# A change to a kernel

A Trainium2 kernel in raw Bass. Each change is traced through the code before it is run; then its result is given, and at the end why.

## The inputs

From the reference program:

~~~python
kernel_name = 'mk_conv_preact_d2_conv_nhwc512_r4_a4fb91'
~~~

The reference program's inputs, by name, type and shape:

~~~text
x: float32 [8, 56, 56, 128]
L0_conv_W_u: float32 [256, 128]
L0_conv_b_u: float32 [256]
L0_conv_W_v: float32 [256, 128]
L0_conv_b_v: float32 [256]
L0_conv_W_o: float32 [128, 256]
L0_conv_b_o: float32 [128]
L0_conv_rpe_in_w: float32 [128, 2]
L0_conv_rpe_in_b: float32 [128]
L0_conv_rpe_h_w: float32 [3, 128, 128]
L0_conv_rpe_h_b: float32 [3, 128]
L0_conv_rpe_out_w: float32 [256, 128]
L0_conv_rpe_out_b: float32 [256]
L1_conv_Wq: float32 [128, 128]
L1_conv_Wk: float32 [128, 128]
L1_conv_Wv: float32 [128, 128]
L1_conv_conv_w: float32 [128, 128, 1, 1]
L1_conv_proj_w: float32 [128, 128]
L1_conv_proj_b: float32 [128]
~~~

## The kernel

This version passes the check below. Parts that the changes do not touch are left out, as marked.

~~~python
from contextlib import ExitStack
import concourse.bass as bass
from concourse import mybir
BATCH, SIDE, CH = 8, 56, 128
TOK = SIDE * SIDE
EXP = 2 * CH
GROUP_CH = 4
TAPS = 2 * SIDE - 1
NFFT = 2 * SIDE
NF = NFFT // 2 + 1
HEADS, HD = 8, 16
TT = 112
TPC = 4
COLS = TT * TPC
NCH = TOK // COLS
RC = 4 * TAPS
NRC = TAPS * NFFT // RC
CC = 8
NCC = EXP // CC
PADW = 64
HK = 96
QKM = 2 * HD + 1
# ... lines 23 to 27 left out
def bcast(ap, axis, n):
    shape = list(ap.shape)
    shape.insert(axis, n)
    return ap.unsqueeze(axis).to_broadcast(shape)
def strided(ap, at, dims):
    return bass.AP(ap.tensor, ap.offset + at, [list(ap.ap[0])] + [list(d) for d in dims])
class Net:
    pass
def scratch(nc, t):
    def dram(name, shape):
        return nc.dram_tensor(name, shape, F32, kind="Internal").ap()
    t.XR = dram("x_rms", (BATCH, CH, TOK))
    t.V = dram("conv_in", (BATCH, SIDE, EXP, PADW))
    t.S = dram("shortcut", (BATCH, CH, TOK))
    t.G = dram("taps", (EXP, TAPS, NFFT))
    t.Y = dram("conv_out", (BATCH, EXP, TOK))
    t.X1 = dram("x_mid", (BATCH, CH, TOK))
    t.XN = dram("x_mid_normed", (BATCH, CH, TOK))
# ... lines 46 to 48 left out
WU, WV, WO, RH, RO, WQ, WK, WVV, PW = 0, 2, 4, 6, 9, 11, 12, 13, 14
def load_weights(nc, t, k):
    with ExitStack() as ctx:
        raw = ctx.enter_context(nc.sbuf_tensor("w_raw", [128, WEIGHT_TILES, 128], F32))
        ps = [ctx.enter_context(nc.psum_tensor(f"w_ps{n}", [128, 512], F32)) for n in range(4)]
# ... lines 54 to 59 left out
        rows = [
# ... lines 61 to 63 left out
            (RH, 3, t.L0_conv_rpe_h_w.rearrange("a p c -> p a c")),
            (RO, 2, t.L0_conv_rpe_out_w.rearrange("(a p) c -> p a c", p=128)),
# ... lines 66 to 68 left out
        biases = [
# ... lines 70 to 72 left out
            (5, 3, t.L0_conv_rpe_h_b.rearrange("a p -> p a")),
            (8, 2, t.L0_conv_rpe_out_b.rearrange("(a p) -> p a", p=128)),
        ]
        consts_in = [(k.ident[:], t.c_ident), (k.avg[:], t.c_avg), (k.fwd_h[:], t.c_fwd_h),
                     (k.fwd_w[:], t.c_fwd_w), (k.tap_p[:], t.c_tap_p), (k.tap_q[:], t.c_tap_q),
                     (k.inv_w[:], t.c_inv_w), (k.inv_h[:], t.c_inv_h), (k.same4[:], t.c_same4), (k.same8[:], t.c_same8),
                     (k.rpe_in[0:2, :], t.L0_conv_rpe_in_w.rearrange("o i -> i o")),
                     (k.rpe_in[2:3, :], t.L0_conv_rpe_in_b.rearrange("(a o) -> a o", a=1)),
                     (k.proj_b[:], t.L1_conv_proj_b.rearrange("(a o) -> a o", a=1).to_broadcast([128, CH]))]
        @block.sync
        def _(sp):
            for at, n, src in rows:
                dst = raw[:, at:at + n, :] if n > 1 else raw[:, at, :]
                sp.dma_start(dst, src).then_inc(loaded, 16)
        @block.scalar
        def _(act):
            for at, n, src in biases:
                act.dma_start(k.bias[:, at:at + n], src, allow_slow_non_contiguous=True).then_inc(consts, 16)
            for dst, src in consts_in:
                act.dma_start(dst, src, allow_slow_non_contiguous=True).then_inc(consts, 16)
            act.wait_ge(consts, 16 * (len(biases) + len(consts_in)))
            act.wait_ge(loaded, 16 * len(rows))
        @block.vector
        def _(dve):
            dve.memset(k.ones[:], 1.0).then_inc(filled, 1)
# ... lines 98 to 104 left out
            dve.tensor_scalar(k.w[:, WVV, :].rearrange("p (d h) -> p d h", h=HEADS), ps[3][:, 128:256].rearrange("p (h d) -> p d h", h=HEADS),
                              2.0, None, ALU.mult).then_inc(copied, 1)
# ... lines 107 to 109 left out
        def _(pe):
            pe.wait_ge(loaded, 16 * len(rows))
            pe.wait_ge(consts, 16 * (len(biases) + len(consts_in)))
            for n in range(4):
                lo, hi = 4 * n, min(4 * n + 4, WEIGHT_TILES)
                for m in range(lo, hi):
                    last = pe.transpose(ps[n][:, 128 * (m - lo):128 * (m - lo) + 128], raw[:, m, :], k.ident[:])
                last.then_inc(turned, 1)
class GroupStats:
    def __init__(self, ctx, nc, name):
        def sb(n, shape):
            return ctx.enter_context(nc.sbuf_tensor(f"{name}_{n}", shape, F32))
        def sem(n):
            return ctx.enter_context(nc.semaphore(f"{name}_{n}"))
# ... lines 124 to 130 left out
        self.scale = sb("scale", [128, 1])
        self.shift = sb("shift", [128, 1])
        self.ps = ctx.enter_context(nc.psum_tensor(f"{name}_ps", [128, 512], F32))
# ... lines 134 to 137 left out
    def on_vector(self, dve, b):
        dve.wait_ge(self.s_parts, (b + 1) * NCH)
        dve.sem_inc(self.s_seen, 1)
# ... lines 141 to 146 left out
        dve.tensor_tensor(self.dev2[:], self.dev[:], self.dev[:], ALU.mult).then_inc(self.s_dev2, 1)
        dve.wait_ge(self.s_dev_ps, b + 1)
        dve.tensor_tensor(self.var[:], self.ps[:, 2:3], self.gm[:, 1:2], ALU.add).then_inc(self.s_var, 1)
        dve.wait_ge(self.s_var, b + 1)
        dve.tensor_scalar(self.var[:], self.var[:], 1e-5, None, ALU.add).then_inc(self.s_var_eps, 1)
        dve.wait_ge(self.s_std, b + 1)
        dve.reciprocal(self.scale[:], self.std[:]).then_inc(self.s_scale, 1)
        dve.wait_ge(self.s_scale, b + 1)
        dve.tensor_scalar(self.shift[:], self.gm[:, 0:1], self.scale[:, 0:1], -1.0, ALU.mult, ALU.mult).then_inc(self.s_shift, 1)
# ... lines 156 to 161 left out
    def on_scalar(self, act, b):
        act.wait_ge(self.s_var_eps, b + 1)
        act.activation(self.std[:], self.var[:], ACT.Sqrt).then_inc(self.s_std, 1)
def project_in(nc, t, k):
    with ExitStack() as ctx:
        def sb(n, shape):
            return ctx.enter_context(nc.sbuf_tensor(n, shape, F32))
        def psum(n):
            return ctx.enter_context(nc.psum_tensor(n, [128, 512], F32))
        def sem(n):
            return ctx.enter_context(nc.semaphore(n))
        x_in = [sb(f"x_in{n}", [TT, NCH * TPC, CH]) for n in range(2)]
        xT, xg, xr, short = ([sb(f"{n}{m}", [128, TOK]) for m in range(2)] for n in ("xT", "xg", "xr", "short"))
        sq = [sb(f"x_sq{n}", [128, COLS]) for n in range(2)]
        rt, rt_eps, rinv = sb("rt", [TT, NCH * TPC]), sb("rt_eps", [TT, NCH * TPC]), sb("rinv", [TT, NCH * TPC])
# ... lines 177 to 179 left out
        ps_ss = psum("ps_sumsq")
        ps_t, ps_bc, ps_v = ([psum(f"{n}{m}") for m in range(2)] for n in ("ps_turn", "ps_bcast", "ps_v"))
# ... lines 182 to 188 left out
        def cols(c):
            return slice(c * COLS, (c + 1) * COLS)
        def images(eng, body):
# ... lines 192 to 195 left out
            with eng.Fori(0, BATCH // 2 - 1) as i:
# ... lines 197 to 201 left out
        def _(sp):
            with sp.Fori(0, BATCH // 2) as i:
                for a in range(2):
                    b = i * 2 + a
                    sp.wait_ge(x_turned, b * NCH + NCH)
                    src = t.x_rows[bass.ds(b * TOK, TOK), :]
                    sp.dma_start(x_in[a][:], src.rearrange("(a p) c -> p a c", p=TT)).then_inc(x_loaded[a], 16)
# ... lines 209 to 213 left out
        def _(pe):
            pe.sem_inc(x_turned, 2 * NCH)
            pe.sem_inc(ss_ready, 2)
            def body(b, a, turn, norm, project):
                if turn:
                    pe.wait_ge(x_loaded[a], (b + 2 - a) * 8 + 16)
                for c in range(NCH + 1):
                    if c < NCH and project:
                        pe.wait_ge(rinv_ready, b + 1)
                        for m in range(TPC):
                            last = pe.transpose(ps_bc[c % 2][:, m * TT:(m + 1) * TT], rinv[:, c * TPC + m:c * TPC + m + 1].to_broadcast([TT, 128]),
                                                k.ident[0:TT, 0:TT])
                        last.then_inc(bc_ready, 1)
                    if c < NCH and turn:
                        pe.wait_ge(x_copied, (b + 2) * NCH + c + 1)
                        for m in range(TPC):
                            last = pe.transpose(ps_t[(a * NCH + c) % 2][:, m * TT:(m + 1) * TT], x_in[a][:, c * TPC + m, :], k.ident[0:TT, 0:TT])
                        last.then_inc(x_turned, 1)
                    if c and norm:
                        pe.wait_ge(sq_ready, (b + 1) * NCH + c)
                        for m in range(TPC):
                            last = pe.matmul(ps_ss[0:TT, (c - 1) * TPC + m:(c - 1) * TPC + m + 1], sq[(c - 1) % 2][:, m * TT:(m + 1) * TT], k.ones[:, 0:1],
                                             start=True, stop=True)
                        last.then_inc(ss_ready, 1)
# ... lines 238 to 246 left out
        def _(act):
            act.sem_inc(x_copied, 2)
            act.sem_inc(v_ready, 2)
            for n in range(2):
                act.sem_inc(v_stored[n], 32)
                act.sem_inc(xr_stored[n], 16)
                act.sem_inc(short_stored[n], 16)
            act.wait_ge(v_cleared, 2)
            def body(b, a, turn, norm, project):
                def silu(c):
                    n = (a * NCH + c) % 2
                    act.wait_ge(v_stored[n], (b - a) * (NCH * 16) + ((a * NCH + c) // 2 + 1) * 32)
                    for h in range(2):
                        act.wait_ge(v_ps_ready, (b * NCH + c) * 2 + h + 1)
                        act.activation(v_sb[n][:, h, :, 0:SIDE], ps_v[h][:, 0:COLS].rearrange("p (r w) -> p r w", w=SIDE), ACT.Silu,
                                       bias=k.bias[:, 2 + h:3 + h]).then_inc(v_ready, 1)
                def store(c):
                    n = (a * NCH + c) % 2
                    act.wait_ge(v_ready, (b * NCH + c) * 2 + 4)
                    for h in range(2):
                        dst = t.V[bass.ds(b, 1), c * ROWS:(c + 1) * ROWS, h * 128:(h + 1) * 128, :]
                        act.dma_start(dst.rearrange("b r c w -> c (b r) w"), v_sb[n][:, h]).then_inc(v_stored[n], 16)
                if turn:
                    act.wait_ge(copies_read, b + 3)
                for c in range(NCH + 2):
                    if c > 1 and project:
                        silu(c - 2)
                    if c < NCH and turn:
                        act.wait_ge(x_turned, (b + 4) * NCH + c + 1)
                        act.activation(xT[a][:, cols(c)], ps_t[(a * NCH + c) % 2][:, 0:COLS], ACT.Copy).then_inc(x_copied, 1)
                    if c < NCH and norm:
                        act.wait_ge(xg_ready, (b + 1) * NCH + c + 1)
                        act.wait_ge(ss_ready, (b + 1) * NCH + c + 1)
                        act.activation(sq[c % 2][:], xg[1 - a][:, cols(c)], ACT.Square).then_inc(sq_ready, 1)
                    if c > 1 and project:
                        store(c - 2)
                if turn:
                    gs.on_scalar(act, b + 2)
                if norm:
                    act.wait_ge(ss_ready, (b + 2) * NCH + 2)
                    act.activation(rt[:], ps_ss[0:TT, 0:NCH * TPC], ACT.Sqrt, scale=1.0 / CH).then_inc(rt_ready, 1)
                    act.wait_ge(short_ready, (b + 2) * NCH)
                    act.dma_start(t.S[bass.ds(b + 1, 1)].rearrange("b p t -> (b p) t"), short[1 - a][:]).then_inc(short_stored[1 - a], 16)
                if project:
                    act.wait_ge(xr_ready, b * NCH + NCH + 1)
                    act.dma_start(t.XR[bass.ds(b, 1)].rearrange("b p t -> (b p) t"), xr[a][:]).then_inc(xr_stored[a], 16)
            images(act, body)
            for n in range(2):
                act.wait_ge(xr_stored[n], 16 * (BATCH // 2 + 1))
                act.wait_ge(short_stored[n], 16 * (BATCH // 2 + 1))
                act.wait_ge(v_stored[n], 32 * (BATCH * NCH // 2 + 1))
        @block.vector
        def _(dve):
            dve.sem_inc(copies_read, 2)
            dve.sem_inc(xr_ready, 1)
            def body(b, a, turn, norm, project):
                if norm:
                    dve.wait_ge(short_stored[1 - a], (b - a) * 8 + 16 + 16 * a)
                    if project:
                        dve.wait_ge(xr_ready, b * NCH + 1)
                if project:
                    dve.wait_ge(xr_stored[a], (b - a) * 8 + 16)
                for c in range(NCH + 1):
                    if c and project:
                        dve.wait_ge(bc_ready, b * NCH + c)
                        dve.tensor_tensor(xr[a][:, cols(c - 1)], xg[a][:, cols(c - 1)], ps_bc[(c - 1) % 2][:, 0:COLS], ALU.mult).then_inc(xr_ready, 1)
                    if c < NCH and norm:
                        dve.tensor_scalar(xg[1 - a][:, cols(c)], xT[1 - a][:, cols(c)], gs.scale[:, 0:1], gs.shift[:, 0:1], ALU.mult, ALU.add)\
                           .then_inc(xg_ready, 1)
                    if c and turn:
                        dve.wait_ge(x_copied, (b + 2) * NCH + c + 2)
                        dve.bn_stats(gs.parts[:, c - 1, :], xT[a][:, cols(c - 1)]).then_inc(gs.s_parts, 1)
                    if c < NCH and norm:
                        dve.wait_ge(xg_ready, (b + 1) * NCH + c + 1)
                        dve.scalar_tensor_tensor(out=short[1 - a][:, cols(c)], in0=xT[1 - a][:, cols(c)], scalar=k.bias[:, 4:5],
                                                 in1=xg[1 - a][:, cols(c)], op0=ALU.add, op1=ALU.add).then_inc(short_ready, 1)
                if norm:
                    dve.wait_ge(short_ready, (b + 2) * NCH)
                    dve.sem_inc(copies_read, 1)
                if turn:
                    gs.on_vector(dve, b + 2)
                if norm:
                    dve.wait_ge(rt_ready, b + 2)
                    dve.tensor_scalar(rt_eps[:], rt[:], 1e-8, None, ALU.add).then_inc(eps_ready, 1)
                    dve.wait_ge(eps_ready, b + 2)
                    dve.reciprocal(rinv[:], rt_eps[:]).then_inc(rinv_ready, 1)
                    dve.wait_ge(rinv_ready, b + 2)
            images(dve, body)
def make_taps(nc, t, k):
    with ExitStack() as ctx:
        def sb(n, shape):
            return ctx.enter_context(nc.sbuf_tensor(n, shape, F32))
        def psum(n):
            return ctx.enter_context(nc.psum_tensor(n, [128, 512], F32))
        def sem(n):
            return ctx.enter_context(nc.semaphore(n))
# ... lines 343 to 480 stand in the diff
        def sb(n, shape):
            return ctx.enter_context(nc.sbuf_tensor(n, shape, F32))
        def psum(n):
            return ctx.enter_context(nc.psum_tensor(n, [128, 512], F32))
        def sem(n):
            return ctx.enter_context(nc.semaphore(n))
        g_in = sb("g_in", [TAPS, CC, TAPS])
        g_half = sb("g_half", [TAPS, 2, CC, NF])
        spec = [sb(f"spec{n}", [NFFT, 2, PC]) for n in range(2)]
        v_in = [sb(f"v_in{n}", [HK, CC * PADW]) for n in range(2)]
        x_half = [sb(f"x_half{n}", [120, CC // 2, 2, NF]) for n in range(2)]
        terms = sb("terms", [NFFT, 4, PC])
        prod = [sb(f"prod{n}", [NFFT, 2, PC]) for n in range(2)]
        q_half = sb("q_half", [2 * NF, CC // 2, 2, SIDE])
        y_sb = [sb(f"y_sb{n}", [2 * SIDE, CC // 2, SIDE]) for n in range(2)]
        ps_g, ps_x, ps_q, ps_y = psum("ps_g"), psum("ps_x"), psum("ps_q"), psum("ps_y")
        ps_z = [[psum(f"ps_z{m}{n}") for n in range(2)] for m in range(2)]
        cleared = sem("bufs_cleared")
        g_loaded, g_ps, g_read, spec_read = sem("g_loaded"), sem("g_ps"), sem("g_read"), sem("spec_read")
        v_loaded = [sem(f"v_loaded{n}") for n in range(2)]
        x_ps, x_half_r, z_ps, terms_r, prod_r, q_ps, q_r = (sem(n) for n in ("x_ps", "x_half_r", "z_ps", "terms_r", "prod_r", "q_ps", "q_r"))
        y_ps, y_r = sem("y_ps"), sem("y_r")
        y_stored = [sem(f"y_stored{n}") for n in range(2)]
        block = ctx.enter_context(nc.Block())
        def chunks(eng, body):
            with eng.Fori(0, NCC // 2 - 1) as i:
                for a in range(2):
                    body(i * 2 + a, a)
            for a in range(2):
                body(NCC - 2 + a, a)
        def inside(c, b=0):
            return not isinstance(c, int) or c * BATCH + b < NCC * BATCH
        @block.sync
        def _(sp):
            def load_taps(c):
                sp.dma_start(g_in[:], t.G[bass.ds(c * CC, CC), :, 0:TAPS].rearrange("c p q -> p c q")).then_inc(g_loaded, 16)
            load_taps(0)
            sp.wait_ge(cleared, 2)
            def body(c, a):
                for b in range(BATCH):
                    sp.wait_ge(x_ps, c * BATCH + b + 1)
                    sp.dma_start(v_in[b % 2][0:SIDE, :], t.V[b, :, bass.ds(c * CC, CC), :].rearrange("h c w -> h (c w)")).then_inc(v_loaded[b % 2], 16)
                    if b == 2 and inside(c + 1):
                        sp.wait_ge(g_ps, c * 4 + 2)
                        load_taps(c + 1)
            chunks(sp, body)
        @block.gpsimd
        def _(pool):
            for n in range(2):
# ... lines 530 to 533 left out
        def _(pe):
            pe.sem_inc(x_ps, 2)
            def taps(c, part):
                if not isinstance(c, int) or c or part:
# ... lines 538 to 540 left out
                if part < 2:
                    for x in range(4):
                        last = pe.matmul(ps_g[0:TAPS, x * 2 * NF:(x + 1) * 2 * NF], g_in[:, 4 * part + x, :], k.tap_p[:], start=True, stop=True)
                else:
                    for ri in range(2):
                        last = pe.matmul(ps_g[0:NFFT, 0:PC], k.tap_q[:, 2 * (part - 2) + ri, :],
                                         g_half[:, ri].rearrange("p c f -> p (c f)"), start=(ri == 0), stop=(ri == 1))
                last.then_inc(g_ps, 1)
            def image_h(n, b):
                pe.wait_ge(v_loaded[b % 2], (n - b) * 8 + (b // 2 + 1) * 16)
                pe.wait_ge(x_half_r, n + 1)
                for c in range(CC // 2):
                    last = pe.matmul(ps_x[0:120, c * 2 * NF:(c + 1) * 2 * NF], v_in[b % 2][:, c * 2 * PADW:c * 2 * PADW + 120], k.fwd_h[:],
                                     start=True, stop=True)
                last.then_inc(x_ps, 1)
            def image_w(n, b):
                pe.wait_ge(x_half_r, n + 2)
                pe.wait_ge(terms_r, n + 1)
                for x in range(2):
                    last = pe.matmul(ps_z[b % 2][x][0:NFFT, 0:PC], k.fwd_w[:, x, :], x_half[b % 2][:].rearrange("p c a f -> p (c a f)"), start=True, stop=True)
                last.then_inc(z_ps, 1)
            def back_w(n, b):
                pe.wait_ge(prod_r, n * 2 + 4)
                for c in range(CC // 2):
                    for x in range(2):
                        last = pe.matmul(ps_q[0:2 * NF, c * NFFT:(c + 1) * NFFT], prod[b % 2][:, x, c * 2 * NF:(c + 1) * 2 * NF],
                                         k.inv_w[:, x, :], start=(x == 0), stop=(x == 1))
                last.then_inc(q_ps, 1)
            def back_h(n):
                pe.wait_ge(q_r, n + 1)
                pe.wait_ge(y_r, n + 1)
                for x in range(2):
                    last = pe.matmul(ps_y[0:2 * SIDE, 0:CC // 2 * SIDE], k.inv_h[:, x, :], q_half[:, :, x, :],
                                     start=(x == 0), stop=(x == 1))
                last.then_inc(y_ps, 1)
            for part in range(4):
                taps(0, part)
# ... lines 578 to 582 left out
            def body(c, a):
                for b in range(BATCH):
# ... lines 585 to 591 left out
                    if b < 4 and inside(c + 1):
                        taps(c + 1, b)
            chunks(pe, body)
        @block.scalar
        def _(act):
            act.sem_inc(x_half_r, 1)
            for n in range(2):
                act.sem_inc(y_stored[n], 32)
            def copy_x(n, b):
                act.wait_ge(x_ps, n + 3)
                for a, lo in ((0, 0), (1, 64)):
                    for x, to in ((0, 0), (1, 64)):
                        src = ps_x[lo:lo + SIDE, 0:PC].rearrange("p (c x f) -> p c x f", x=2, f=NF)[:, :, x]
                        last = act.activation(x_half[b % 2][to:to + SIDE, :, a], src, ACT.Copy)
                last.then_inc(x_half_r, 1)
            def copy_taps(c, a, part):
                act.wait_ge(g_ps, c * 4 + part + 1)
                if part < 2:
                    act.activation(g_half[:, :, 4 * part:4 * part + 4, :].rearrange("p r c f -> p c r f"),
                                   ps_g[0:TAPS, 0:PC].rearrange("p (c r f) -> p c r f", r=2, f=NF), ACT.Copy).then_inc(g_read, 1)
# ... lines 612 to 614 left out
            def store(c, b):
                act.wait_ge(y_r, c * BATCH + b + 2)
                dst = t.Y[b, bass.ds(c * CC, CC), :].rearrange("(c a) (h w) -> a h c w", a=2, w=SIDE)
                for x in range(2):
                    act.dma_start(dst[x], y_sb[b % 2][x * SIDE:(x + 1) * SIDE]).then_inc(y_stored[b % 2], 16)
# ... lines 620 to 624 left out
            def body(c, a):
                for b in range(BATCH):
# ... lines 627 to 633 left out
                    if b:
                        store(c, b - 1)
                store(c, BATCH - 1)
# ... lines 637 to 640 left out
        def _(dve):
            dve.sem_inc(y_r, 1)
            dve.sem_inc(terms_r, 2)
            dve.sem_inc(spec_read, 2)
            dve.sem_inc(prod_r, 2)
            def multiply(n, b, a):
                dve.wait_ge(z_ps, n + 1)
                dve.wait_ge(prod_r, n * 2 + 2)
                for x, s, z in ((0, 0, 0), (1, 1, 1), (2, 0, 1), (3, 1, 0)):
                    last = dve.tensor_tensor(terms[:, x, :], spec[a][:, s, :], ps_z[b % 2][z][0:NFFT, 0:PC], ALU.mult)
                last.then_inc(terms_r, 1)
                dve.wait_ge(terms_r, n + 3)
                dve.tensor_tensor(prod[b % 2][:, 0, :], terms[:, 0, :], terms[:, 1, :], ALU.subtract).then_inc(prod_r, 1)
                dve.tensor_tensor(prod[b % 2][:, 1, :], terms[:, 2, :], terms[:, 3, :], ALU.add).then_inc(prod_r, 1)
# ... lines 655 to 660 left out
            def body(c, a):
                for b in range(BATCH):
# ... lines 663 to 665 left out
                    elif inside(c + 1):
                        dve.sem_inc(spec_read, 1)
# ... lines 668 to 671 left out
def project_out(nc, t, k):
    with ExitStack() as ctx:
        def sb(n, shape):
            return ctx.enter_context(nc.sbuf_tensor(n, shape, F32))
        def psum(n):
            return ctx.enter_context(nc.psum_tensor(n, [128, 512], F32))
        def sem(n):
            return ctx.enter_context(nc.semaphore(n))
# ... lines 680 to 688 left out
        ps_u = [psum(f"ps_u{n}") for n in range(4)]
        ps = [psum(f"ps_wo{n}") for n in range(2)]
# ... lines 691 to 696 left out
        def images(eng, body):
            with eng.Fori(0, BATCH // 2 - 1) as i:
# ... lines 699 to 702 left out
        def cols(c):
            return slice(c * COLS, (c + 1) * COLS)
        def inside(n):
            return not isinstance(n, int) or n < N
        @block.sync
        def _(sp):
            def load(b, a):
                for x, (lo, hi) in enumerate(PARTS):
                    at, part = slice(lo * COLS, hi * COLS), loaded[a * len(PARTS) + x]
                    sp.wait_ge(x1_ready, b * NCH + hi)
                    for dst, src in ((xr[a][:, at], t.XR[bass.ds(b, 1), :, at]), (s[a][:, at], t.S[bass.ds(b, 1), :, at])):
                        sp.dma_start(dst, src.rearrange("b p t -> (b p) t")).then_inc(part, 16)
                    sp.dma_start(y[a][:, :, at], t.Y[bass.ds(b, 1)].rearrange("b (a p) t -> p (b a) t", p=128)[:, :, at]).then_inc(part, 16)
            def store(b, a):
                sp.wait_ge(x1_ready, b * NCH + 3 * NCH)
                sp.dma_start(t.X1[bass.ds(b, 1)].rearrange("b p t -> (b p) t"), x1[a][:]).then_inc(x1_stored[a], 16)
                sp.wait_ge(xn_ready, b * 4 + 12)
                sp.dma_start(t.XN[bass.ds(b, 1)].rearrange("b p t -> (b p) t"), xn[:]).then_inc(xn_stored, 16)
            for a in range(2):
                load(a, a)
            with sp.Fori(1, BATCH // 2) as i:
                for a in range(2):
                    load(i * 2 + a, a)
                    store(i * 2 + a - 2, a)
            for a in range(2):
                store(BATCH - 2 + a, a)
        @block.tensor
        def _(pe):
# ... lines 731 to 738 left out
            def body(b, a):
                for c in range(NCH):
# ... lines 741 to 743 left out
                    for h in range(2):
                        last = pe.matmul(ps[m][:, 0:COLS], k.w[:, WO + h, :], z[m][:, h, :], start=(h == 0), stop=(h == 1))
                    last.then_inc(o_ps, 1)
# ... lines 747 to 753 left out
        def _(dve):
            dve.sem_inc(x1_ready, 2 * NCH)
            dve.sem_inc(z_ready, 2)
            def gated(b, at):
                n = b * NCH + at
                dve.wait_ge(u_ready, n * 2 + 6)
                dve.tensor_tensor(z[at % 2][:], u[at % 2][:], y[at // NCH % 2][:, :, cols(at % NCH)], ALU.mult).then_inc(z_ready, 1)
            def body(b, a):
                dve.wait_ge(x1_stored[a], (b - a) * 8 + 16)
                dve.wait_ge(xn_ready, b * 4 + 4)
                for c in range(NCH):
# ... lines 765 to 768 left out
                    dve.tensor_tensor(x1[a][:, cols(c)], s[a][:, cols(c)], ps[m][:, 0:COLS], ALU.add).then_inc(x1_ready, 1)
# ... lines 770 to 776 left out
        def _(pool):
            def body(b, a):
                pool.wait_ge(gs.s_shift, b + 1)
                pool.wait_ge(xn_stored, (b + 1) * 16)
                pool.sem_inc(norm_seen, 1)
                for m in range(4):
                    at = slice(m * TOK // 4, (m + 1) * TOK // 4)
                    pool.tensor_scalar(xn[:, at], x1[a][:, at], gs.scale[:, 0:1], gs.shift[:, 0:1], ALU.mult, ALU.add).then_inc(xn_ready, 1)
            images(pool, body)
        @block.scalar
        def _(act):
            act.sem_inc(u_ready, 4)
            act.sem_inc(xn_ready, 8)
            act.sem_inc(xn_stored, 16)
            for m in range(2):
                act.sem_inc(x1_stored[m], 16)
            def silu(b, at):
                n, m = b * NCH + at, at % 2
                for h in range(2):
                    act.wait_ge(u_ps, n * 2 + h + 1)
                    act.wait_ge(z_ready, n + 1)
                    act.activation(u[m][:, h, :], ps_u[2 * m + h][:, 0:COLS], ACT.Silu, bias=k.bias[:, h:h + 1]).then_inc(u_ready, 1)
# ... lines 799 to 809 left out
def attend(nc, t, k):
    TB, BPB, GB, GU = 112, 4, 28, 14
    NB = BATCH * TOK // (TB * BPB)
    NU = 2 * NB
    UPI = NU // BATCH
    AHEAD = 3
    NIN = 3
    RPI = TOK // 16
    RH = RPI // 2
    with ExitStack() as ctx:
        def sb(n, shape):
            return ctx.enter_context(nc.sbuf_tensor(n, shape, F32))
        def psum(n, shape=(128, 512)):
            return ctx.enter_context(nc.psum_tensor(n, list(shape), F32))
        def sem(n):
            return ctx.enter_context(nc.semaphore(n))
        xn = [sb(f"xn_in{m}", [128, BPB * TB]) for m in range(3)]
        qkv = [sb(f"qkv{m}", [TB, BPB, 3 * CH]) for m in range(2)]
        sq = [sb(f"sq{m}", [TB, 2, 3 * CH]) for m in range(2)]
        nsq, nsc, nrm, rn = ([sb(f"{n}{m}", [TB, BPB, 24]) for m in range(2)] for n in ("nsq", "nsq_c", "nrm", "rnorm"))
        st_v = [sb(f"st_v{m}", [TB, BPB, CH]) for m in range(2)]
# ... lines 831 to 844 left out
        res = [sb(f"res{m}", [RH, 4, CH]) for m in range(4)]
        ps_a, ps_m, ps_o, ps_f = (psum(n) for n in ("ps_qkv", "ps_mix", "ps_o", "ps_fin"))
        ps_s, ps_l = psum("ps_s", (128, 2, 512)), psum("ps_l", (128, 2, 512))
# ... lines 848 to 863 left out
        ROUNDS = (BATCH) * UPI + 3 + 8
# ... lines 865 to 867 left out
        def _(sp):
            def load_xn(n):
                if n >= 3:
                    sp.wait_ge(qkv_ps, (n - 2) * BPB)
                b, c = n // NCH, n % NCH
                sp.dma_start(xn[n % 3][:], t.XN[b, :, c * BPB * TB:(c + 1) * BPB * TB]).then_inc(xn_loaded[n % 3], 16)
            def turn(n):
                sp.wait_ge(st_r, n + 1)
                at = slice(n * BPB * TB, (n + 1) * BPB * TB)
                sp.dma_start(t.VT[at].rearrange("(j p) x -> p j x", p=TB), st_v[n % 2][:]).then_inc(st_stored[n % 2], 16)
                sp.dma_start(t.QK[at].rearrange("(j p) h x -> p j (h x)", p=TB), st_qk[n % 2][:].rearrange("p j h x -> p j (h x)")).then_inc(st_stored[n % 2], 16)
                m = n % NIN
                if n < NIN:
                    sp.wait_ge(cleared, m + 1)
                else:
                    sp.wait_ge(o_r, 2 * (n - NIN) + 2)
                sp.wait_ge(st_stored[n % 2], 32 * (n // 2 + 1))
                v = t.VT[at].rearrange("(g r a q) (d h) -> a q d g r h", q=4, r=2, a=2, h=HEADS)
                for a in range(2):
                    for q in range(4):
                        at8 = (4 * a + q) * HEADS
                        sp.dma_start(vb[m][64 * a + q:64 * a + 64:4, :, :, at8:at8 + HEADS], v[a, q]).then_inc(in_loaded[m], 16)
                sp.dma_start(qk[m][:], t.QK[at].rearrange("(g n) h x -> (n h) g x", n=16)).then_inc(in_loaded[m], 16)
            for n in range(3):
                load_xn(n)
            for n in range(NB):
                if n + 3 < NB:
                    load_xn(n + 3)
                if n % NCH == 3:
                    b = n // NCH
                    if b > 1:
                        sp.wait_ge(f_ps, 8 * (b - 1))
                    sp.dma_start(x1[b % 2][:], t.X1[b]).then_inc(x1_loaded[b % 2], 16)
                turn(n)
        @block.gpsimd
        def _(pool):
            for m in range(NIN):
                pool.memset(vb[m][:], 0.0).then_inc(cleared, 1)
            for i in range(NU):
# ... lines 907 to 909 left out
                pool.tensor_tensor(kb[i % 2][:], bcast(km[i % 2][:], 3, 4), bcast(bcast(k.same4[:], 1, HD), 1, GU), ALU.mult).then_inc(k_r, 1)
        @block.tensor
        def _(pe):
            def project(bk):
# ... lines 914 to 918 left out
                pe.matmul(ps_a[0:TB, 0:3 * CH], xn[n % 3][:, j * TB:(j + 1) * TB], k.w[:, WQ:WQ + 3, :].rearrange("p a c -> p (a c)"),
# ... lines 920 to 922 left out
            def scores(i):
# ... lines 924 to 929 left out
                for g, gb in groups(i):
                    for a in range(2):
                        to = ps_s[64 * a:64 * a + 64, g // 7, g % 7 * 64:g % 7 * 64 + 64]
                        last = pe.matmul(to, v[:, gb, a, :], v[:, gb, a, :], start=True, stop=True)
                last.then_inc(s_ps, 1)
            def mix(i):
# ... lines 936 to 940 left out
                for g, gb in groups(i):
                    for a in range(2):
                        rows = slice(64 * a, 64 * a + 64)
                        last = pe.matmul(ps_m[rows, g * QKM:(g + 1) * QKM], eb[i % 2][rows, g, :], qk[n % NIN][rows, gb, 0:QKM], start=True, stop=True)
                last.then_inc(m_ps, 1)
            def logits(i):
# ... lines 947 to 950 left out
                for g in range(GU):
                    for s in range(4):
                        rows, half = slice(32 * s, 32 * s + 32), 64 * (s % 2)
                        last = pe.matmul(ps_l[half:half + 64, s // 2, g * HD:(g + 1) * HD], kb[i % 2][rows, g].rearrange("p d m -> p (d m)"), qm[i % 2][rows, g, :],
                                         start=True, stop=True)
                last.then_inc(l_ps, 1)
            def outputs(i):
# ... lines 958 to 961 left out
                for g, gb in groups(i):
                    for a in range(2):
                        last = pe.matmul(ps_o[64 * a:64 * a + 64, g * HD:(g + 1) * HD], vb[n % NIN][:, gb, a, :], pn[i % 2][:, a, g, :], start=True, stop=True)
                last.then_inc(o_ps, 1)
            def final(b, u):
                lo, e0 = u // 4 * RH, u % 4 * 4
# ... lines 968 to 972 left out
                for e in range(4):
                    to = ps_f[0:RH, e * CH:(e + 1) * CH]
                    pe.matmul(to, oT[b % 2][:, e0 + e, lo:lo + RH], k.w[:, PW, :], start=True, stop=False)
                    at = (e0 + e) * RPI + lo
                    last = pe.matmul(to, x1[b % 2][:, at:at + RH], k.ident[:], start=False, stop=True)
# ... lines 978 to 998 left out
        def _(act):
# ... lines 1000 to 1010 left out
            def root(n):
                act.wait_ge(nsc_r, n + 1)
                act.activation(nrm[n % 2][:], nsc[n % 2][:], ACT.Sqrt).then_inc(nrm_r, 1)
# ... lines 1014 to 1031 left out
            def store(b, u):
                act.wait_ge(f_r, b * 8 + u + 1)
                lo, e0 = u // 4 * RH, u % 4 * 4
                rows = t.out_rows[b * TOK:(b + 1) * TOK].rearrange("(e r) c -> r e c", e=HD)
                act.dma_start(rows[lo:lo + RH, e0:e0 + 4, :], res[u % 4][:]).then_inc(out_stored[u % 4], 16)
# ... lines 1037 to 1060 left out
        def _(dve):
            def squares(pr):
                n, a = pr // 2, pr % 2
                dve.wait_ge(qkv_read, pr * 2 + 2)
                dve.tensor_reduce(nsq[n % 2][:, 2 * a:2 * a + 2, :], sq[pr % 2][:].rearrange("p j (h d) -> p j h d", d=HD), AX, ALU.add).then_inc(nsq_r, 1)
# ... lines 1066 to 1068 left out
            def normalize(n):
                a = n % 2
                dve.wait_ge(nrm_r, n + 1)
                dve.reciprocal(rn[a][:], nrm[a][:]).then_inc(rn_r, 1)
                if n >= 2:
                    dve.wait_ge(st_stored[a], 32 * (n // 2))
                dve.tensor_copy(st_qk[a][:, :, :, QKM], nrm[a][:, :, 16:24])
                dve.wait_ge(rn_r, n + 1)
                for x, at in ((0, 0), (1, HD + 1)):
                    dve.tensor_tensor(st_qk[a][:, :, :, at:at + HD], qkv[a][:, :, x * CH:(x + 1) * CH].rearrange("p j (h d) -> p j h d", d=HD),
                                      bcast(rn[a][:, :, 8 * x:8 * x + 8], 3, HD), ALU.mult)
                dve.tensor_tensor(st_v[a][:].rearrange("p j (d h) -> p j d h", h=HEADS), qkv[a][:, :, 2 * CH:].rearrange("p j (d h) -> p j d h", h=HEADS),
                                  bcast(rn[a][:, :, 16:24], 2, HD), ALU.mult).then_inc(st_r, 1)
# ... lines 1082 to 1151 left out
        def sb(n, shape):
            return ctx.enter_context(nc.sbuf_tensor(n, shape, F32))
        k.w = sb("weights", [128, WEIGHT_TILES, 128])
        k.bias = sb("biases", [128, 10])
        k.ident, k.avg, k.ones = sb("ident", [128, 128]), sb("group_avg", [128, 128]), sb("ones", [128, 128])
        k.rpe_in = sb("rpe_in", [3, 128])
# ... lines 1158 to 1168 left out
def tables():
# ... lines 1170 to 1172 left out
    taps = np.arange(TAPS) - (SIDE - 1)
# ... lines 1174 to 1187 left out
    cq, sq = np.cos(a), np.sin(a)
# ... lines 1189 to 1206 left out
def kernel(**inputs):
# ... lines 1208 to 1216 left out
    t.__dict__.update({n[3:]: nc.dram_tensor(n, a.shape, _mybir.dt.from_np(a.dtype), kind="ExternalInput").ap()
# ... lines 1218 to 1224 left out
~~~

## The check

Each version is built for the chip and then run in the instruction-level simulator with its race detector on. The run must end, and the outputs must be finite and agree with the reference within bounds. A version can fail by a data race, a semaphore race, a deadlock, NaN or inf, wrong values, a read of memory that it has not written, or a refusal by the build. The simulator fills memory that was never written with NaN and refuses most reads of bytes that still belong to an earlier tile.

## Change 1, to the kernel above

~~~diff
--- before.py
+++ after.py
@@ -343,138 +343,153 @@
         W = 4
         STEPS = NRC // W
         ROUNDS = 4
+        LAST = (ROUNDS - 1) * STEPS
         acts = sb("acts", [128, NRC * RC])
-        coords = [sb(f"coords{n}", [3, W * RC]) for n in range(2)]
-        pos, sq = ([sb(f"{n}{m}", s) for m in range(count)] for n, s, count in
-                         (("pos_relu", [128, RC], 2 * W), ("pos_sq", [128, RC], W)))
-        rt, rt_eps, rinv = sb("pos_rt", [TAPS, 4 * W]), sb("pos_eps", [TAPS, 4 * W]), sb("pos_rinv", [TAPS, 4 * W])
+        coords = sb("coords", [128, STEPS, RC])
+        rpe4 = sb("rpe_in4", [128, 128])
+        hb = sb("rpe_h_b4", [128, ROUNDS - 1, 128])
+        norm = sb("pos_norm", [128, STEPS, RC])
+        sq = [sb(f"pos_sq{m}", [128, RC]) for m in range(W)]
+        rt, rinv = ([sb(f"{n}{m}", [128, RC]) for m in range(2)] for n in ("pos_rt", "pos_rinv"))
         taps = [sb(f"taps_sb{n}", [128, 2, RC]) for n in range(4)]
         ps_t = [psum(f"ps_pos{n}") for n in range(W)]
+        ps_ss = psum("ps_pos_ss")
         ps_bc = [psum(f"ps_pos_bc{n}") for n in range(3)]
-        ps_ss = psum("ps_pos_ss")
-        c_loaded = [sem(f"coords_loaded{n}") for n in range(2)]
+        c_loaded = sem("coords_loaded")
         lin, relu, sqr, ss, rt_s = sem("pos_lin"), sem("pos_relu_r"), sem("pos_sq_r"), sem("pos_ss"), sem("pos_rt_r")
-        eps, inv, bc, act_r = sem("pos_eps_r"), sem("pos_inv"), sem("pos_bc"), sem("acts_ready")
-        g_ps, g_sb = sem("taps_ps"), sem("taps_copied")
+        n_r, inv, bc, act_r = sem("pos_norm_r"), sem("pos_inv"), sem("pos_bc"), sem("acts_ready")
+        g_ps, g_lo, g_hi = sem("taps_ps"), sem("taps_lo_copied"), sem("taps_hi_copied")
         g_stored = [sem(f"taps_stored{n}") for n in range(4)]
         block = ctx.enter_context(nc.Block())
+        flat = t.G.rearrange("(a p) r q -> p a (r q)", p=128)
         def at_cols(n):
-            return bass.ds(n * RC, RC)
+            return slice(n * RC, (n + 1) * RC)
         @block.sync
         def _(sp):
-            for s in range(STEPS):
-                if s >= 2:
-                    sp.wait_ge(lin, (s - 1) * W)
-                sp.dma_start(coords[s % 2][:], t.c_coords[:, s * W * RC:(s + 1) * W * RC]).then_inc(c_loaded[s % 2], 16)
+            for m in range(W):
+                at = 32 * m
+                src = t.c_coords.rearrange("i (s m c) -> i s m c", m=W, c=RC)[:, :, m, :]
+                sp.dma_start(coords[at:at + 3], src).then_inc(c_loaded, 16)
+                sp.dma_start(rpe4[at:at + 3, :], k.rpe_in[:]).then_inc(c_loaded, 16)
+                sp.dma_start(hb[at:at + 1], t.L0_conv_rpe_h_b.rearrange("(o a) p -> o a p", o=1)).then_inc(c_loaded, 16)
+            for at in range(NRC):
+                sp.wait_ge(g_lo, at + 1)
+                sp.wait_ge(g_hi, at + 1)
+                sp.dma_start(flat[:, :, at_cols(at)], taps[at % 4][:]).then_inc(g_stored[at % 4], 16)
+            for n in range(4):
+                sp.wait_ge(g_stored[n], 16 * (NRC // 4))
         @block.tensor
         def _(pe):
-            def linear(r, s):
+            def linear(i):
+                r, s = i // STEPS, i % STEPS
+                if i == 0:
+                    pe.wait_ge(c_loaded, 16 * 3 * W)
                 for m in range(W):
-                    at = (s + r * STEPS) * W + m
-                    if r or not isinstance(s, int) or s:
-                        pe.wait_ge(relu, at - W + 1)
+                    if i:
+                        pe.wait_ge(sqr, (i - 1) * W + m + 1)
+                        pe.wait_ge(relu, (i - 1) * W + m + 1)
                     if r == 0:
-                        pe.wait_ge(c_loaded[s % 2], (s // 2 + 1) * 16)
-                        lhs, rhs = k.rpe_in[:], coords[s % 2][:, m * RC:(m + 1) * RC]
+                        rows = slice(32 * m, 32 * m + 3)
+                        pe.matmul(ps_t[m][:, 0:RC], rpe4[rows, :], coords[rows, s, :], start=True, stop=True).then_inc(lin, 1)
                     else:
-                        pe.wait_ge(act_r, at - NRC + 1 + 2 * W)
-                        lhs, rhs = k.w[:, RH + r - 1, :], acts[:, at_cols(s * W + m)]
-                    pe.matmul(ps_t[m][:, 0:RC], lhs, rhs, start=True, stop=True).then_inc(lin, 1)
-            def sums_and_spread(at, spread_last, first):
+                        pe.matmul(ps_t[m][:, 0:RC], k.w[:, RH + r - 1, :], acts[:, at_cols(s * W + m)], start=True, stop=False)
+                if r:
+                    pe.wait_ge(n_r, i - STEPS + 1)
+                    for m in range(W):
+                        row = slice(32 * m, 32 * m + 1)
+                        pe.matmul(ps_t[m][:, 0:RC], hb[row, r - 1, :], norm[row, s, :], start=False, stop=True).then_inc(lin, 1)
+            def sums(i):
+                pe.wait_ge(sqr, i * W + W)
+                if i:
+                    pe.wait_ge(rt_s, i)
                 for m in range(W):
-                    pe.wait_ge(sqr, at * W + m + 1)
-                    for x in range(4):
-                        last = pe.matmul(ps_ss[0:TAPS, 4 * m + x:4 * m + x + 1], sq[m][:, x * TAPS:(x + 1) * TAPS], k.ones[:, 0:1],
-                                         start=True, stop=True)
-                    if m == W - 1:
-                        last.then_inc(ss, 1)
-                    if spread_last:
-                        spread(at - 1, m, first)
-            def spread(at, m, first):
-                pe.wait_ge(inv, at + 1)
-                if m == 3:
-                    pe.wait_ge(act_r, at * W + 1 + 2 * W)
-                elif not first:
-                    pe.wait_ge(act_r, at * W + 2 * W)
-                for x in range(4):
-                    last = pe.transpose(ps_bc[m % 3][:, x * TAPS:(x + 1) * TAPS], rinv[:, 4 * m + x:4 * m + x + 1].to_broadcast([TAPS, 128]),
-                                        k.ident[0:TAPS, 0:TAPS])
-                last.then_inc(bc, 1)
-            linear(0, 0)
-            for r in range(ROUNDS):
-                def step(s, nxt):
-                    known = r == 0 and isinstance(s, int)
-                    sums_and_spread(s + r * STEPS, not (known and s == 0), known and s == 1)
-                    if nxt is not None:
-                        linear(*nxt)
-                if r == 0:
-                    for s in range(STEPS - 1):
-                        step(s, (r, s + 1))
-                else:
-                    with pe.Fori(0, STEPS - 1) as s:
-                        step(s, (r, s + 1))
-                step(STEPS - 1, (r + 1, 0) if r + 1 < ROUNDS else None)
-            for m in range(W):
-                spread(ROUNDS * STEPS - 1, m, False)
-            with pe.Fori(0, NRC // 2) as i:
-                for n in range(2):
-                    at = i * 2 + n
-                    pe.wait_ge(act_r, at + (ROUNDS - 1) * NRC + 1 + 2 * W)
-                    for h in range(2):
-                        pe.wait_ge(g_sb, at * 2 + h + 1)
-                        pe.matmul(ps_t[2 * n + h][:, 0:RC], k.w[:, RO + h, :], acts[:, at_cols(at)], start=True, stop=True).then_inc(g_ps, 1)
+                    last = pe.matmul(ps_ss[32 * m:32 * m + 32, 0:RC], k.ones[:, 0:32], sq[m][:], start=True, stop=True)
+                last.then_inc(ss, 1)
+            def spread(i):
+                pe.wait_ge(inv, i - LAST + 1)
+                for m in range(W):
+                    at = (i - LAST) * W + m
+                    if at >= 3:
+                        pe.wait_ge(act_r, at - 2)
+                    row = slice(32 * m, 32 * m + 1)
+                    pe.matmul(ps_bc[at % 3][:, 0:RC], k.ones[row, :], rinv[i % 2][row, :], start=True, stop=True).then_inc(bc, 1)
+            for i in range(ROUNDS * STEPS):
+                linear(i)
+                if i:
+                    sums(i - 1)
+                if i - 2 >= LAST:
+                    spread(i - 2)
+            sums(ROUNDS * STEPS - 1)
+            spread(ROUNDS * STEPS - 2)
+            spread(ROUNDS * STEPS - 1)
+            for at in range(NRC):
+                pe.wait_ge(act_r, at + 1)
+                for h in range(2):
+                    if at >= 2:
+                        pe.wait_ge(g_hi if h else g_lo, at - 1)
+                    else:
+                        pe.wait_ge(relu, ROUNDS * NRC)
+                    pe.matmul(ps_t[2 * (at % 2) + h][:, 0:RC], k.w[:, RO + h, :], acts[:, at_cols(at)], start=True, stop=True).then_inc(g_ps, 1)
         @block.scalar
         def _(act):
-            for n in range(4):
-                act.sem_inc(g_stored[n], 16)
-            for r in range(ROUNDS):
-                bias = 0.0 if r == 0 else k.bias[:, 4 + r:5 + r]
-                def step(s, half):
-                    for m in range(W):
-                        at = (s + r * STEPS) * W + m
-                        act.wait_ge(lin, at + 1)
-                        act.activation(sq[m][:], ps_t[m][:, 0:RC], ACT.Square, bias=bias).then_inc(sqr, 1)
-                        act.wait_ge(act_r, at + 1)
-                        act.activation(pos[half * W + m][:], ps_t[m][:, 0:RC], ACT.Relu, bias=bias).then_inc(relu, 1)
-                    act.wait_ge(ss, s + r * STEPS + 1)
-                    act.activation(rt[:], ps_ss[0:TAPS, 0:4 * W], ACT.Sqrt, scale=1.0 / CH).then_inc(rt_s, 1)
-                with act.Fori(0, STEPS // 2) as i:
-                    for a in range(2):
-                        step(i * 2 + a, (r * STEPS + a) % 2)
-                step(STEPS - 1, (r * STEPS + STEPS - 1) % 2)
-            act.wait_ge(act_r, ROUNDS * NRC + 2 * W)
-            act.sem_inc(g_sb, 4)
-            flat = t.G.rearrange("(a p) r q -> p a (r q)", p=128)
-            def store(at, n):
-                act.wait_ge(g_sb, at * 2 + 6)
-                act.dma_start(flat[:, :, at_cols(at)], taps[n][:]).then_inc(g_stored[n], 16)
-            with act.Fori(0, NRC // 4) as i:
-                for n in range(4):
-                    at = i * 4 + n
-                    act.wait_ge(g_stored[n], i * 16 + 16)
-                    for h in range(2):
-                        act.wait_ge(g_ps, at * 2 + h + 1)
-                        act.activation(taps[n][:, h, :], ps_t[2 * (n % 2) + h][:, 0:RC], ACT.Identity,
-                                       bias=k.bias[:, 8 + h:9 + h]).then_inc(g_sb, 1)
-                    store(at, n)
-            for n in range(4):
-                act.wait_ge(g_stored[n], 16 * (NRC // 4 + 1))
+            def squares(i):
+                for m in range(W):
+                    act.wait_ge(lin, i * W + m + 1)
+                    if i and m == 0:
+                        act.wait_ge(ss, i)
+                    act.activation(sq[m][:], ps_t[m][:, 0:RC], ACT.Square).then_inc(sqr, 1)
+            def root(i):
+                act.wait_ge(ss, i + 1)
+                if i >= 2:
+                    act.wait_ge(n_r, i - 1)
+                act.activation(rt[i % 2][:], ps_ss[:, 0:RC], ACT.Sqrt, scale=1.0 / CH).then_inc(rt_s, 1)
+            for i in range(ROUNDS * STEPS):
+                squares(i)
+                root(i)
+            for at in range(NRC):
+                if at >= 4:
+                    act.wait_ge(g_stored[at % 4], 16 * (at // 4))
+                act.wait_ge(g_ps, at * 2 + 1)
+                act.activation(taps[at % 4][:, 0, :], ps_t[2 * (at % 2)][:, 0:RC], ACT.Identity, bias=k.bias[:, 8:9]).then_inc(g_lo, 1)
         @block.vector
         def _(dve):
-            dve.sem_inc(act_r, 2 * W)
-            with dve.Fori(0, ROUNDS * STEPS // 2) as i:
-                for half in range(2):
-                    at = i * 2 + half
-                    dve.wait_ge(rt_s, at + 1)
-                    dve.tensor_scalar(rt_eps[:], rt[:], 1e-8, None, ALU.add).then_inc(eps, 1)
-                    dve.wait_ge(eps, at + 1)
-                    dve.reciprocal(rinv[:], rt_eps[:]).then_inc(inv, 1)
-                    dve.wait_ge(inv, at + 1)
-                    for m in range(W):
-                        dve.wait_ge(bc, at * W + m + 1)
-                        dve.wait_ge(relu, at * W + m + 1)
-                        dve.tensor_tensor(acts[:, at_cols(at % STEPS * W + m)], pos[half * W + m][:], ps_bc[m % 3][:, 0:RC], ALU.mult)\
-                           .then_inc(act_r, 1)
+            def rectify(i):
+                for m in range(W):
+                    dve.wait_ge(lin, i * W + m + 1)
+                    dve.tensor_scalar(acts[:, at_cols(i % STEPS * W + m)], ps_t[m][:, 0:RC], 0.0, None, ALU.max).then_inc(relu, 1)
+            def update(i):
+                s = i % STEPS
+                dve.wait_ge(rt_s, i + 1)
+                if i < STEPS:
+                    dve.tensor_scalar(norm[:, s, :], rt[i % 2][:], 1e-8, None, ALU.add).then_inc(n_r, 1)
+                else:
+                    dve.wait_ge(n_r, i - STEPS + 1)
+                    dve.scalar_tensor_tensor(out=norm[:, s, :], in0=norm[:, s, :], scalar=1e-8, in1=rt[i % 2][:], op0=ALU.mult, op1=ALU.add).then_inc(n_r, 1)
+                if i >= LAST:
+                    dve.wait_ge(n_r, i + 1)
+                    if i >= LAST + 2:
+                        dve.wait_ge(bc, (i - LAST - 1) * W)
+                    dve.reciprocal(rinv[i % 2][:], norm[:, s, :]).then_inc(inv, 1)
+            def normalize(i):
+                for m in range(W):
+                    at = (i - LAST) * W + m
+                    dve.wait_ge(bc, at + 1)
+                    dve.wait_ge(relu, i * W + m + 1)
+                    dve.tensor_tensor(acts[:, at_cols(at)], acts[:, at_cols(at)], ps_bc[at % 3][:, 0:RC], ALU.mult).then_inc(act_r, 1)
+            for i in range(ROUNDS * STEPS):
+                rectify(i)
+                if i:
+                    update(i - 1)
+                if i - 2 >= LAST:
+                    normalize(i - 2)
+            update(ROUNDS * STEPS - 1)
+            normalize(ROUNDS * STEPS - 2)
+            normalize(ROUNDS * STEPS - 1)
+            for at in range(NRC):
+                if at >= 4:
+                    dve.wait_ge(g_stored[at % 4], 16 * (at // 4))
+                dve.wait_ge(g_ps, at * 2 + 2)
+                dve.tensor_scalar(taps[at % 4][:, 1, :], ps_t[2 * (at % 2) + 1][:, 0:RC], k.bias[:, 9:10], None, ALU.add).then_inc(g_hi, 1)
 def convolve(nc, t, k):
     PC = CC * NF
     with ExitStack() as ctx:
~~~

### Trace

1. The hunks in order.
- Constants: `LAST = (ROUNDS - 1) * STEPS` is added.
- Buffers: `coords` becomes one [128, STEPS, RC] tensor; `rpe4`, `hb` and `norm` are new; `pos` goes; `rt` and `rinv` become two [128, RC] tensors each. PSUM keeps 4 `ps_t`, 1 `ps_ss` and 3 `ps_bc`.
- Semaphores: one `c_loaded`; `eps` goes; `n_r`, `g_lo` and `g_hi` are added; `g_sb` goes.
- SP: 12 loads, then 28 stores.
- PE: `linear`, `sums`, `spread` and the tap matmuls are rewritten, the bias entering by a one-row matmul.
- ACT: Square, Sqrt and the low tap half. DVE: `rectify`, `update`, `normalize` and the high tap half.

2. Sizes. TAPS=111, NFFT=112, RC=444, NRC=111*112/444=28, STEPS=7, LAST=21, 28 steps in all. An output of 444 fp32 is 1776 bytes, inside a 2 KiB bank. Banks: 4+1+3=8, all used, as before. SBUF: `coords` 12432, `norm` 12432, `sq` 7104, `rt` and `rinv` 7104, `taps` 14208, `acts` 49728, `hb` 1536, `rpe4` 512, which is about 105 KB plus the constants. That is far from the limit.

3. Is deferring the normalisation the same function? Let N0 = rms(x0)+eps. `acts` now holds relu(x0) without division. Round 1 computes W*relu(x0) + b*N0 = N0*x1. Its rms is N0*rms(x1), and the wanted N1 = N0*(rms(x1)+eps) = rt + 1e-8*N0. The line `in0=norm..., scalar=1e-8, in1=rt..., op0=ALU.mult, op1=ALU.add` gives that. N is positive, so relu commutes with it. At i >= 21, `reciprocal(norm)` and `normalize` divide by N3. The old bias column 4+r (5 to 7) is h_b row r-1, matching `hb[row, r - 1, :]`. Round 0 gets its bias from row 2 of `rpe_in`. The values agree.

4. Loads. `c_coords` as "i (s m c)" at m is [3, 7, 444], and `coords[at:at+3]` has the same shape. `hb[at:at+1]` is [1, 3, 128]. There are 12 DMAs, so 192, and PE waits `16 * 3 * W` = 192. That is the full total, so a partial count from another DMA cannot meet it. `k.rpe_in` was waited for by ACT in the earlier phase.

5. Unwritten rows? Only rows 32m to 32m+2 of `coords` and `rpe4`, and row 32m of `hb`, are filled, and only those are read. `ps_ss[32*m:32*m+32]` for m = 0..3 covers all 128 partitions with M=32, so `rt`, `norm` and `rinv` are written in full. `k.ones` is memset over [128, 128].

6. Matmul legality. Row starts 0, 32, 64 and 96 with K=3 or K=1 are legal tile rows. The four `sums` outputs sit in different quadrants of one bank, so each start=True clears only its own quadrant. In `linear`, r>0, each bank gets start=True, stop=False, then start=False on the same 444 columns; the groups are in separate banks, so nothing clears them. Could row tiles meet in one bank? Row tile m writes `ps_t[m]` only, and its partner in that bank is the full-array K=128 matmul, which occupies every row group, so the two are not separate row tiles side by side. In `spread`, m=0 and m=3 of a step share a bank, but `act_r >= at-2` comes between.

7. WAR on `ps_t`. `linear(i)` waits `sqr` and `relu` at (i-1)*4+m+1, both readers of the earlier contents. For i=7, m=0 that is 25, and it also covers `rectify(0)`, which wrote acts chunk 0 at relu=1. `rectify(7)` overwrites chunk 0 after lin=29, signalled by the later bias matmul; the Trainium skill's TensorE page says matmuls complete in program order, so the K=128 read is over.

8. `norm`. `linear(7)` waits n_r >= 1, from `update(0)`. `update(7)` waits rt_s >= 8, which follows ss 8, sqr 32 and lin 32, so the PE read of `norm` row s=0 is over. Its own RAW is closed by `n_r, i - STEPS + 1` = 1. The reciprocal waits n_r >= i+1.

9. `rt` and `sq`. `root(i)` waits n_r >= i-1, so `update(i-2)` has read the slot. `squares(i)` waits ss >= i before rewriting `sq`. `sums(i)` waits rt_s >= i before rewriting `ps_ss`. All correct.

10. `rinv` and `ps_bc`. `update(23)` waits bc >= 4, the end of `spread(21)`, which used slot 1. `update(27)` waits bc >= 20, the end of `spread(25)`. `spread` at=3 waits act_r >= 1, so chunk 0 was consumed from bank 0; at=27 waits 25. `normalize` waits bc at+1 and relu i*4+m+1.

11. Deadlock? First trip: PE `linear(0)`; ACT `squares(0)` makes sqr 4, then `root(0)` waits ss 1; PE does `linear(1)`, waiting sqr and relu up to 4, then `sums(0)`. DVE `rectify(0)`, `rectify(1)`, then `update(0)`. Trip 23: PE does `linear(23)`, `sums(22)`, `spread(21)`; `spread(21)` needs inv 1 from `update(21)` in DVE trip 22, and at=3 needs act_r 1 from `normalize(21)`. That follows `update(22)`, which needs rt_s 23, from ss 23 by `sums(22)`, issued before the spread. Last trip: `sums(27)` needs rt_s 27, `update(27)` needs rt_s 28 and bc 20, then `spread(26)`, `spread(27)`. No cycle.

12. Tap phase. at<2 waits relu >= 112, and PE already waited sqr 112 in `sums(27)`, so both readers of `ps_t` are done. at=2, h=0 waits g_lo >= 1, and h=1 waits g_hi >= 1. g_ps: ACT waits 2at+1, DVE 2at+2. The slot reuse at=4 waits g_stored[0] >= 16. SP stores after both halves, and the end waits 112 on each of four, 7 stores each. The waits match.

13. Two readers in one bank. `act.wait_ge(lin, i * W + m + 1)` then Square, and `dve.wait_ge(lin, i * W + m + 1)` then max, both read `ps_t[m][:, 0:RC]`. Nothing orders them. Earlier both reads were on ACT. The Trainium skill's PSUM page says ScalarE and VectorE reads of one bank and quadrant at once raise a collision on silicon, reads against reads included. Is it a race under the check? Neither access writes, so no conflict by data exists; whether the detector flags reads against reads by bank is not shown. This stays open as the only exposure.

14. Operands. `ALU.max` with an immediate, a [128,1] bias as add operand, and an immediate scalar in `scalar_tensor_tensor` are ordinary forms; each DVE instruction has at most one PSUM input, and all SBUF inputs start at partition 0. GpSimd is not used.

15. Weighing. Counts, buffers, algebra and progress all close. The riskiest new access is the shared read of `ps_t[m]` by ACT and DVE; for data it is closed by the paired `sqr` and `relu` waits in `linear`, but the bank overlap rests on the detector passing read-read pairs. The forecast is a pass, with a PSUM bank conflict as the alternative.

Verdict before the run: it passes the check (chance of passing: 70 in 100).

### Result

The version failed with a data race.

~~~text
PsumBankConflict: PSUM bank conflict (core 0): Activation READ(ps_pos0) and the earlier DVE READ(ps_pos0) both use PSUM bank 0, partitions 0-31, and nothing orders them: the earlier instruction is DVE instruction #312 and engine Activation is only synchronized with DVE instructions through #311.
Prior Instruction I-3449 : DVE TensorScalarPtr wait:S[pos_lin]>=1 out=[dt.float32@acts_set:[[12432, 128], [1, 444]]] in=[dt.float32@ps_pos0_set:[[512, 128], [1, 444]], 0] op0=AluOpType.max reverse0=False op1=AluOpType.bypass reverse1=False apply_transpose=False is_tensor_scalar_addr=False is_scalar_tensor_tensor=False is_tensor_tensor_scan=False negate_second_output=False  update:S[pos_relu_r]++1
Current Instruction I-3034 : ACT Activation wait:S[pos_lin]>=1 out=[dt.float32@pos_sq0_set:[[444, 128], [1, 444]]] in=[dt.float32@ps_pos0_set:[[512, 128], [1, 444]], 0, 1, 0] func=ActivationFunctionType.Square  update:S[pos_sq_r]++1
~~~

## Trying a fix

Step 13 found this: ACT's Square and DVE's max both read `ps_pos0` after `pos_lin` >= 1, with no edge between them, which is the reported bank 0 conflict. `rectify` has to wait for Square's `sqr` count; that covers all four `ps_t` banks in every round.

~~~diff
--- before.py
+++ after.py
@@ -457,4 +457,5 @@
                 for m in range(W):
                     dve.wait_ge(lin, i * W + m + 1)
+                    dve.wait_ge(sqr, i * W + m + 1)
                     dve.tensor_scalar(acts[:, at_cols(i % STEPS * W + m)], ps_t[m][:, 0:RC], 0.0, None, ALU.max).then_inc(relu, 1)
             def update(i):
~~~

Each max now follows the Square of its own bank, and `linear` already waits for both before rewriting it. The new risk is a cycle: `squares(i)` needs `sums(i-1)`, which PE issues after `linear(i)`, and `root(i-1)` needs only `update(i-3)`, an earlier DVE trip. No cycle closes. In the tap phase ACT and DVE read different banks. What remains is a fault hidden behind the first, perhaps the full-array and one-row matmuls sharing a bank. Chance of passing: 86 in 100.

The patched version passed the check.

The run confirms that one added wait, `dve.wait_ge(sqr, i * W + m + 1)`, is enough for the check, and that no second fault hid behind it; the patched version was not run on a chip. It cures the fault and gives up only a max that starts before its own Square. The forecast's "`root(i-1)` needs only `update(i-3)`" is false: `root(i-1)` also waits `ss` >= i, from `sums(i-1)`.

## Why change 1 failed

The deciding rule comes from the Trainium skill's PSUM page: ScalarE and VectorE reads of one bank and quadrant at once raise `PSUM_COLLISION` and mostly return wrong data. Before the change, Square and Relu both ran on ACT, so that engine's queue kept them apart. A chip would be harmed if the reads overlap, which is likely since one matmul releases both (not run).

The trace in hindsight. Step 13 found the exact pair and quoted both waits, then went wrong with "Neither access writes, so no conflict by data exists". It left open whether the detector ignores two reads, though the page it had just cited includes reads against reads. The printed lines already showed equal `lin` counts on two engines and no `sqr` or `relu` wait in `squares` or `rectify`.

Step 15 then called the access closed for data "by the paired `sqr` and `relu` waits in `linear`". Those waits protect the bank from PE's next write and say nothing about ACT against DVE. For the bank overlap, the 70 in 100 rested on the detector passing read-read pairs, which nothing shown supported.

The recounted figures of steps 2, 4, 7, 10 and 12 hold: 105056 bytes of SBUF, 192 for the loads, 25 for i=7, `bc` 4 and 20, and `g_lo` 1 at at=2. The trace named no second fault, and the passing run of the patched version showed none.

To carry over. When a change puts two accesses to one PSUM bank and quadrant on different engines, look for waits that order one after the other, directly or through other engines. This holds for two reads and for disjoint columns as well. A shared producer wait and a later writer's wait leave the two free to collide in the bank.
